# A change to a kernel

A Trainium2 kernel in raw Bass. Each change is traced through the code before it is run; then its result is given, and at the end why.

## The inputs

The reference program's inputs, by name, type and shape:

~~~text
x: float32 [64, 256, 512]
ctx_1024: float32 [64, 256, 512]
g_xattn: float32 [1]
g_ffn: float32 [1]
L0_xattn_ffn_w: float32 [512, 512]
L0_xattn_ffn_b: float32 [512]
L0_ffn_W_r: float32 [512, 512]
L0_ffn_W_k: float32 [512, 512]
L0_ffn_W_v: float32 [512, 512]
L0_ffn_mu_r: float32 [512]
L0_ffn_mu_k: float32 [512]
~~~

## The kernel

This version passes the check below. Parts that the changes do not touch are left out, as marked.

~~~python
from contextlib import ExitStack
import concourse.bass as bass
from concourse import mybir
F32 = mybir.dt.float32
F32R = mybir.dt.float32r
ALU = mybir.AluOpType
ACT = mybir.ActivationFunctionType
AX_X = mybir.AxisListType.X
P = 128
HEADS = 16
LN_EPS = 1e-5
def flamingo_block(nc, x, ctx_in, ctx_t, g_xattn, g_ffn, w_t, bias, mu, out):
    NB, T, D = x.shape
    HD = D // HEADS
    NU = T // P
    KC = D // P
    GR = P // HD
    CH = HEADS // GR
    SUMMED = 1
    assert NU == 2 and KC == 4 and GR == 4 and CH == 4 and HD == 32
    QK = 3 * HD
    ST = QK + 1
    es = ExitStack()
    with es:
        def sb(name, shape, dt=F32):
            return es.enter_context(nc.sbuf_tensor(name, shape, dt))
        def sem(name):
            return es.enter_context(nc.semaphore(name))
        o_dram = nc.dram_tensor("o_dram", [CH, GR, HD, GR, T // GR], F32, kind="Internal").ap()
        q_dram = nc.dram_tensor("q_dram", [2, CH, 2, HD, GR, T], F32, kind="Internal").ap()
        k_dram = nc.dram_tensor("k_dram", [2, CH, 2, HD, GR, T], F32, kind="Internal").ap()
        w_hi = [sb(f"w_hi{n}", [P, KC, D], F32R) for n in range(4)]
        w_lo = [sb(f"w_lo{n}", [P, KC, D], F32R) for n in range(4)]
        W_X, W_R, W_K, W_V = range(4)
# ... lines 35 to 82 left out
        bank = [es.enter_context(nc.psum_tensor(f"bank{n}", [P, 512], F32)) for n in range(8)]
# ... lines 84 to 163 left out
        def after(eng, s, value):
            if not isinstance(value, int) or value > 0:
                eng.wait_ge(s, value)
        def first_sequence(b):
            return isinstance(b, int) and b == 0
        def on(b):
            return not isinstance(b, int) or 0 <= b < NB
        def half_weight(w, n):
            return w[n // 2][:, 2 * (n % 2):2 * (n % 2) + 2, :].rearrange("p c n -> p (c n)")
        def by_tile(o, u):
            return o[:, :, P * u:P * u + P].rearrange("p k (g a) -> p k g a", g=2 * GR)
        def pipeline(eng, iteration):
            for i in range(-3, 4):
                iteration(i, i % 2)
            with eng.Fori(6, NB // 2 + 2) as pair:
                iteration(pair * 2 - 8, 0)
                iteration(pair * 2 - 7, 1)
            for i in range(NB - 4, NB + 3):
                iteration(i, i % 2)
# ... lines 183 to 185 left out
            def load_w(i, parts, when):
                if isinstance(i, int) and i == when:
                    sp.wait_ge(setup_act, 1)
                    for n in parts:
                        sp.dma_start(w_raw[n].rearrange("p (c n) -> p c n", c=2),
                                     w_t[n // 2].rearrange("(h c p) n -> h p c n", h=2, p=P)[n % 2]
                                     ).then_inc(w_loaded[n], 16)
            def load_x(b):
                if on(b):
                    after(sp, x_normed, NU * b)
                    for m in range(GR):
                        part = slice(P // 2 * (m % 2), P // 2 * (m % 2) + P // 2)
                        sp.dma_start(x_ln[part, m // 2, :],
                                     x[b].rearrange("(r m) d -> m r d", m=GR)[m]).then_inc(x_loaded, 16)
            def load_k(b):
                if on(b):
                    for g in range(GR):
                        sp.dma_start(k_raw[g:P:GR, :, :],
                                     ctx_t[b].rearrange("f (c g) t -> g f c t", g=GR)[g]).then_inc(k_loaded, 16)
# ... lines 205 to 217 left out
            def keys_written(b):
                if on(b) and not first_sequence(b):
                    sp.wait_ge(k_written, 32 * (b + 1))
            def stack_k(b, c, par):
                if on(b):
                    after(sp, st_ready, HEADS * (b - 1) + GR * c + GR)
                    if first_sequence(b) and c == 0:
                        sp.wait_ge(k_first, 32)
                    sp.dma_start(k_st[0:2 * HD, c, :, :].bitcast(F32),
                                 k_dram[par, c].rearrange("h f g t -> (h f) g t")).then_inc(k_stacked[c], 16)
                    sp.dma_start(k_st[2 * HD:QK, c, :, :].bitcast(F32), k_dram[par, c, 0]).then_inc(k_stacked[c], 16)
                    if first_sequence(b) and c == 0:
                        sp.wait_ge(k_written, 32)
            def move_m(b, c):
                if on(b):
                    sp.wait_ge(m_copied, CH * b + c + 1)
                    sp.dma_start(q_st[QK:QK + 1, c, :, :].bitcast(F32),
                                 m_t[0:GR * NU, :].bitcast(F32)).then_inc(m_moved[c % 2], 16)
            def write_o(b, c):
                if on(b):
                    sp.wait_ge(o_ready, CH * b + c + 1)
                    sp.dma_start(o_dram[c].rearrange("g f m r -> (g f) (m r)"), o_val[:, c % 2, :]).then_inc(o_written[c % 2], 16)
            def read_o(b, u):
                if on(b):
                    for half in o_written:
                        sp.wait_ge(half, 16 * (2 * b + u + 1))
                    for m in range(GR):
                        sp.dma_start(o_mv[HD * m:HD * m + HD, :, :],
                                     o_dram[2 * u:2 * u + 2, :, :, m, :].rearrange("c g f r -> f (c g) r")
                                     ).then_inc(o_moved, 16)
            def store(b, par):
                if on(b):
                    sp.wait_ge(out_ready, NU * (b + 1))
                    sp.dma_start(out[b].rearrange("(u p) d -> p u d", p=P), x1[:, par, :, :]).then_inc(stored, 16)
            def store_last(b, par):
                for u in range(NU):
                    sp.wait_ge(out_ready, NU * b + u + 1)
                    sp.dma_start(out[b, P * u:P * u + P, :], x1[:, par, u, :]).then_inc(stored, 16)
# ... lines 256 to 299 left out
            def rstd_1(b):
                if on(b):
                    pool.wait_ge(var_ready, b + 1)
                    after(pool, x_normed, NU * b)
                    nc.gpsimd.tensor_tensor(rstd[:, 0, :], ve[:, 0, :], mhalf[:, 0:1].broadcast_to([P, NU]),
                                            ALU.pow).then_inc(rstd_ready, 1)
            def rstd_2(b, u):
                if on(b):
                    pool.wait_ge(var2_ready, NU * b + u + 1)
                    after(pool, xn_ready, NU * (b - 1) + u + 1)
                    nc.gpsimd.tensor_tensor(rstd[:, 1, u:u + 1], ve[:, 1, u:u + 1], mhalf[:, 0:1],
                                            ALU.pow).then_inc(rstd2_ready, 1)
            def o_low(b, u):
                if on(b):
                    pool.wait_ge(o_hi_ready, NU * b + u + 1)
                    after(pool, z_ready, NU * (b - 1) + u + 1)
                    nc.gpsimd.tensor_tensor(by_tile(o_lo, u), o_mv[:, :, :].rearrange("p g (a k) -> p k g a", k=KC),
                                            by_tile(o_hi, u).bitcast(F32), ALU.subtract).then_inc(o_lo_ready, 1)
            def x_diff(b, u):
                if on(b):
                    pool.wait_ge(xt_ready, NU * b + u + 1)
                    after(pool, xr_hi_ready, b)
                    after(pool, xr_lo_ready, b)
                    nc.gpsimd.tensor_tensor(xd[:, :, P * u:P * u + P], xt[:, :, 1 + P * u:1 + P * u + P],
                                            xt[:, :, P * u:P * u + P], ALU.subtract).then_inc(xd_ready, 1)
            def xk_low(b, half):
                if on(b):
                    pool.wait_ge(xk_ready, 2 * b + half + 1)
                    pool.wait_ge(xk_hi_ready, 2 * b + half + 1)
                    after(pool, kt_ready, 2 * b)
                    part = slice(2 * half, 2 * half + 2)
                    nc.gpsimd.tensor_tensor(xk_lo[:, part, :], xm[:, part, :], xk_hi[:, part, :].bitcast(F32),
                                            ALU.subtract).then_inc(xk_lo_ready, 1)
            def xr_low(b):
                if on(b):
                    pool.wait_ge(xr_ready, b + 1)
                    pool.wait_ge(xr_hi_ready, b + 1)
                    after(pool, r_ready, NU * b)
                    nc.gpsimd.tensor_tensor(xr_lo[:, :, :], xd[:, :, :], xr_hi[:, :, :].bitcast(F32),
                                            ALU.subtract).then_inc(xr_lo_ready, 1)
            def ka_square(b, half):
                if on(b):
                    pool.wait_ge(kt_relued, 2 * b + half + 1)
                    part = xm[:, 2 * half:2 * half + 2, :]
                    nc.gpsimd.tensor_tensor(part, part, part, ALU.mult).then_inc(ka_ready, 1)
            def ka_low(b, half):
                if on(b):
                    pool.wait_ge(ka_ready, 2 * b + half + 1)
                    pool.wait_ge(ka_hi_ready, 2 * b + half + 1)
                    after(pool, vv_ready, NU * b)
                    nc.gpsimd.tensor_tensor(ka_lo[:, 2 * half:2 * half + 2, :], xm[:, 2 * half:2 * half + 2, :],
                                            ka_hi[:, 2 * half:2 * half + 2, :].bitcast(F32),
                                            ALU.subtract).then_inc(ka_lo_ready, 1)
# ... lines 353 to 365 left out
                ka_low(i - 2, 1)
                x_diff(i - 1, 1)
                xk_low(i - 1, 0)
                xk_low(i - 1, 1)
                o_low(i, 0)
            pipeline(pool, iteration)
        @block.scalar
        def _(act):
            act.dma_start(mu_sb[:, 0, :], mu[0]).then_inc(setup_loaded, 16)
            act.dma_start(mu_sb[:, 1, :], mu[1]).then_inc(setup_loaded, 16)
            for n, gate in enumerate((g_xattn, g_ffn)):
                act.dma_start(gates[:, n:n + 1],
                             gate.rearrange("(a n) -> a n", a=1).broadcast_to([P, 1])).then_inc(setup_loaded, 16)
            act.wait_ge(setup_pool, 2)
            nc.scalar.activation(ident_r[:, :], ident_raw, ACT.Copy).then_inc(setup_act, 1)
            act.wait_ge(setup_ones, 1)
            act.wait_ge(setup_loaded, 64)
            nc.scalar.activation(tg[:, :], gates[:, :], ACT.Tanh).then_inc(setup_act, 1)
            def split_high(i, n, when):
                if isinstance(i, int) and i == when:
                    act.wait_ge(w_loaded[n], 16)
                    nc.scalar.activation(half_weight(w_hi, n), w_raw[n], ACT.Copy).then_inc(w_hi_ready, 1)
            def weights_split(i):
                if isinstance(i, int) and i == 1:
                    act.wait_ge(w_lo_ready, 8)
            def load_x1(b, par):
                if on(b):
                    after(act, stored, 16 * (b - 1))
                    act.dma_start(x1[:, par, :, :], x[b].rearrange("(u p) d -> p u d", p=P)).then_inc(x1_loaded, 16)
            def load_v(b, part):
                if on(b) and not first_sequence(b):
                    after(act, pv_ready, CH * (b - 1) + 3 + part)
                    act.dma_start(v_pos[:, :, v_cols[part]],
                                  ctx_in[b].rearrange("(v p) d -> p v d", p=P)[:, :, v_cols[part]]
                                  ).then_inc(v_loaded[part], 16)
            def load_first_v(i):
                if isinstance(i, int) and i == -1:
                    act.dma_start(b_all[:, :],
                                  bias.rearrange("(a n) -> a n", a=1).broadcast_to([P, D])).then_inc(bias_loaded, 16)
                    for part in range(2):
                        act.dma_start(v_pos[:, :, v_cols[part]],
                                      ctx_in[0].rearrange("(v p) d -> p v d", p=P)[:, :, v_cols[part]]
                                      ).then_inc(v_loaded[part], 16)
            def write_q(b, par):
                if on(b):
                    act.wait_ge(q_hi_ready, b + 1)
                    act.wait_ge(q_lo_ready, b + 1)
                    groups = slice(0, CH)
                    if first_sequence(b):
                        groups = slice(1, CH)
                        for half, tile in enumerate((q_high, q_raw)):
                            act.dma_start(q_dram[par, 0, half].rearrange("f g t -> (f g) t"),
                                          tile[:, 0, :]).then_inc(q_first, 16)
                    for half, tile in enumerate((q_high, q_raw)):
                        act.dma_start(q_dram[par, groups, half].rearrange("c f g t -> (f g) c t"),
                                      tile[:, groups, :]).then_inc(q_written, 16)
            def stack_q(b, c, par):
                if on(b):
                    if first_sequence(b) and c == 0:
                        act.wait_ge(q_first, 32)
                    else:
                        act.wait_ge(q_written, 32 * (b + 1))
                    act.dma_start(q_st[0:HD, c, :, :].bitcast(F32), q_dram[par, c, 0]).then_inc(q_stacked[c], 16)
                    act.dma_start(q_st[HD:QK, c, :, :].bitcast(F32),
                                  q_dram[par, c].rearrange("h f g t -> (h f) g t")).then_inc(q_stacked[c], 16)
            def relu_v(b, part):
                if on(b):
                    act.wait_ge(v_loaded[part], 16 * (b + 1))
                    nc.scalar.activation(v_pos[:, :, v_cols[part]], v_pos[:, :, v_cols[part]],
                                         ACT.Relu).then_inc(v_ready, 1)
            def q_copy(b, u):
                if on(b):
                    act.wait_ge(q_turned, NU * b + u + 1)
                    after(act, q_written, 32 * b)
                    nc.scalar.activation(q_raw[:, :, P * u:P * u + P],
                                         tp_bank[:, :].rearrange("p (c t) -> p c t", c=CH),
                                         ACT.Relu).then_inc(q_copied, 1)
            def q_halve(b):
                if on(b):
                    act.wait_ge(q_copied, NU * (b + 1))
                    nc.scalar.activation(q_high[:, :, :].bitcast(F32R), q_raw[:, :, :], ACT.Copy).then_inc(q_hi_ready, 1)
            def k_halve(b):
                if on(b):
                    act.wait_ge(k_loaded, 16 * GR * (b + 1))
                    after(act, k_written, 32 * b)
                    nc.scalar.activation(k_high[:, :, :].bitcast(F32R), k_raw[:, :, :], ACT.Relu).then_inc(k_hi_ready, 1)
            def exponent(b, n):
                if on(b):
                    act.wait_ge(st_ready, HEADS * b + n + 1)
                    if isinstance(b, int) and b == 0 and n == GR:
                        act.wait_ge(w_lo_ready, 2)
                    if n % GR == 0:
                        after(act, pv_ready, CH * b + n // GR - 1)
                    nc.scalar.activation(probs[:, n // GR % 2, n % GR, :, :].rearrange("p v t -> p (v t)"),
                                         st_bank[n % 2][:, :], ACT.Exp).then_inc(exp_ready, 1)
            def sum_exp(b, n):
                if on(b):
                    act.wait_ge(s_maxed, HEADS * b + n + 1)
                    g = n % GR
                    if g == 0:
                        after(act, rsum_ready, b)
                    for u in range(NU):
                        scores = s_bank[n % 2][:, T * u:T * u + T]
                        last = nc.scalar.activation(scores, scores, ACT.Exp,
                                                    bias=m_nat[:, SUMMED % 2, g, u:u + 1].bitcast(F32),
                                                    accum_out=den[:, NU * g + u:NU * g + u + 1])
                    last.then_inc(s_summed, 1)
            def o_high(b, u):
                if on(b):
                    act.wait_ge(o_moved, 16 * GR * (NU * b + u + 1))
                    after(act, z_ready, NU * (b - 1) + u + 1)
                    nc.scalar.activation(by_tile(o_hi, u), o_mv[:, :, :].rearrange("p g (a k) -> p k g a", k=KC),
                                         ACT.Copy).then_inc(o_hi_ready, 1)
            def z_relu(b, u):
                if on(b):
                    act.wait_ge(z_ready, NU * b + u + 1)
                    after(act, xn_turned, NU * (b - 1) + u + 1)
                    nc.scalar.activation(xn[:, u, :], dense_bank[u][:, :], ACT.Relu).then_inc(z_relued, 1)
            def xt_copy(b, u):
                if on(b):
                    act.wait_ge(xn_turned, NU * b + u + 1)
                    after(act, xr_ready, b)
                    nc.scalar.activation(xt[:, :, 1 + P * u:1 + P * u + P],
                                         tp_bank[:, :].rearrange("p (c t) -> p c t", c=KC),
                                         ACT.Copy).then_inc(xt_ready, 1)
            def xk_high(b, half):
                if on(b):
                    act.wait_ge(xk_ready, 2 * b + half + 1)
                    after(act, kt_ready, 2 * b)
                    part = slice(2 * half, 2 * half + 2)
                    nc.scalar.activation(xk_hi[:, part, :], xm[:, part, :], ACT.Copy).then_inc(xk_hi_ready, 1)
            def xr_high(b):
                if on(b):
                    act.wait_ge(xr_ready, b + 1)
                    after(act, r_ready, NU * b)
                    nc.scalar.activation(xr_hi[:, :, :], xd[:, :, :], ACT.Copy).then_inc(xr_hi_ready, 1)
            def kt_relu(b, half):
                if on(b):
                    act.wait_ge(kt_ready, 2 * b + half + 1)
                    act.wait_ge(xk_lo_ready, 2 * b + 2)
                    nc.scalar.activation(xm[:, 2 * half:2 * half + 2, :].rearrange("p c t -> p (c t)"),
                                         dense_bank[half][:, :], ACT.Relu).then_inc(kt_relued, 1)
            def set_bias(b, u):
                if on(b):
                    if isinstance(b, int) and b == 0:
                        act.wait_ge(banks_marked, u + 1)
                        act.wait_ge(bias_loaded, 16)
                    if on(b - 1):
                        act.wait_ge(kt_relued, 2 * (b - 1) + u + 1)
                    nc.scalar.activation(dense_bank[u][:, :], b_all[:, :], ACT.Copy).then_inc(bias_set, 1)
            def ka_high(b, half):
                if on(b):
                    act.wait_ge(ka_ready, 2 * b + half + 1)
                    after(act, vv_ready, NU * b)
                    nc.scalar.activation(ka_hi[:, 2 * half:2 * half + 2, :], xm[:, 2 * half:2 * half + 2, :],
                                         ACT.Copy).then_inc(ka_hi_ready, 1)
            def r_tanh(b, u):
                if on(b):
                    act.wait_ge(r_ready, NU * b + u + 1)
                    after(act, out_ready, NU * (b - 1) + u + 1)
                    nc.scalar.activation(th[:, u, :], dense_bank[u][:, :], ACT.Tanh,
                                         scale=0.5).then_inc(th_ready, 1)
            def iteration(i, par):
                weights_split(i)
                stack_q(i, 3, par)
                if isinstance(i, int) and i == NB + 1:
                    xr_high(i - 2)
                exponent(i, 0)
                sum_exp(i, 6)
                exponent(i, 1)
                sum_exp(i, 7)
                exponent(i, 2)
                kt_relu(i - 2, 0)
                load_v(i, 1)
                set_bias(i - 1, 0)
                exponent(i, 3)
                relu_v(i, 0)
                stack_q(i + 1, 0, 1 - par)
                exponent(i, 4)
                load_x1(i - 1, 1 - par)
                kt_relu(i - 2, 1)
                set_bias(i - 1, 1)
                o_high(i - 1, 1)
                exponent(i, 5)
                if not (isinstance(i, int) and i == NB + 1):
                    xr_high(i - 2)
                split_high(i, 0, -2)
                exponent(i, 6)
                split_high(i, 1, -2)
                z_relu(i - 1, 0)
                q_copy(i + 2, 0)
                exponent(i, 7)
                stack_q(i + 1, 1, 1 - par)
                load_first_v(i)
                split_high(i, 5, -1)
                exponent(i, 8)
                ka_high(i - 2, 0)
                z_relu(i - 1, 1)
                q_copy(i + 2, 1)
                ka_high(i - 2, 1)
                exponent(i, 9)
                xt_copy(i - 1, 0)
                q_halve(i + 2)
                exponent(i, 10)
                r_tanh(i - 2, 0)
                xt_copy(i - 1, 1)
                k_halve(i + 2)
                exponent(i, 11)
                relu_v(i, 1)
                stack_q(i + 1, 2, 1 - par)
                split_high(i, 6, -1)
                split_high(i, 7, -1)
                exponent(i, 12)
                xk_high(i - 1, 0)
                r_tanh(i - 2, 1)
                exponent(i, 13)
                write_q(i + 2, par)
                xk_high(i - 1, 1)
                sum_exp(i + 1, 4)
                exponent(i, 14)
                load_v(i + 1, 0)
                exponent(i, 15)
                sum_exp(i + 1, 5)
                o_high(i, 0)
                split_high(i, 2, -2)
                split_high(i, 3, -2)
                split_high(i, 4, -2)
            pipeline(act, iteration)
        @block.vector
        def _(dve):
            nc.vector.memset(ones_r[:, :].bitcast(F32), 1.0)
            nc.vector.memset(mhalf[:, :], -0.5)
            nc.vector.memset(xt[:, :, 0:1], 0.0)
            nc.vector.memset(k_st[QK:P, :, :, :].bitcast(F32), 1.0).then_inc(setup_ones, 1)
            def split_low(i, n, when):
                if isinstance(i, int) and i == when:
                    dve.wait_ge(w_hi_ready, n + 1)
                    nc.vector.tensor_tensor(half_weight(w_lo, n), w_raw[n], half_weight(w_hi, n).bitcast(F32),
                                            ALU.subtract).then_inc(w_lo_ready, 1)
            def stats_1(b):
                if on(b):
                    dve.wait_ge(x_loaded, 16 * GR * (b + 1))
                    for u in range(NU):
                        last = nc.vector.bn_stats(st6[:, 0, u, :], x_ln[:, u, :])
                    last.then_inc(stat1, 1)
                    dve.wait_ge(stat1, b + 1)
                    nc.vector.memset(carrier[:, :], 0.0)
                    for u in range(NU):
                        last = nc.vector.bn_aggr(mv[:, 0, u, :], st6[:, 0, u, :])
                    last.then_inc(mv1, 1)
                    dve.wait_ge(mv1, b + 1)
                    after(dve, rstd_ready, b)
                    nc.vector.tensor_scalar(ve[:, 0, :], mv[:, 0, :, 1], LN_EPS, float(HD), ALU.add, ALU.mult).then_inc(var_ready, 1)
            def norm_1(b):
                if on(b):
                    dve.wait_ge(rstd_ready, b + 1)
                    after(dve, q_turned, NU * b)
                    for u in range(NU):
                        nc.vector.tensor_scalar(q_nat[:, u, :, :].rearrange("p c (f g) -> p c g f", g=GR),
                                                x_ln[:, u, :].rearrange("p (c g f) -> p c g f", c=CH, g=GR),
                                                mv[:, 0, u, 0:1], rstd[:, 0, u:u + 1],
                                                ALU.subtract, ALU.mult).then_inc(x_normed, 1)
            def q_low(b):
                if on(b):
                    dve.wait_ge(q_hi_ready, b + 1)
                    nc.vector.tensor_tensor(q_raw[:, :, :].bitcast(F32R), q_raw[:, :, :], q_high[:, :, :],
                                            ALU.subtract).then_inc(q_lo_ready, 1)
            def k_low(b):
                if on(b):
                    dve.wait_ge(k_hi_ready, b + 1)
                    nc.vector.scalar_tensor_tensor(out=k_raw[:, :, :].bitcast(F32R), in0=k_raw[:, :, :], scalar=0.0,
                                                   in1=k_high[:, :, :], op0=ALU.max,
                                                   op1=ALU.subtract).then_inc(k_lo_ready, 1)
            def head_max(b, n):
                if on(b):
                    dve.wait_ge(s_ready, HEADS * b + n + 1)
                    c = n // GR
                    if n % GR == 0:
                        after(dve, m_turned, CH * b + c - 1)
                    nc.vector.tensor_reduce(m_nat[:, c % 2, n % GR, :],
                                            s_bank[n % 2][:, :].rearrange("p (u y) -> p u y", u=NU),
                                            AX_X, ALU.max, negate=True).then_inc(s_maxed, 1)
            def copy_m(b, c):
                if on(b):
                    dve.wait_ge(m_turned, CH * b + c + 1)
                    after(dve, m_moved[(c + 1) % 2], 16 * (2 * b + (c + 1) // 2))
                    nc.vector.tensor_copy(m_t[0:GR * NU, :], tp_bank[0:GR * NU, 0:P]).then_inc(m_copied, 1)
            def norm_o(b, c):
                if on(b):
                    dve.wait_ge(pv_ready, CH * b + c + 1)
                    after(dve, o_written[c % 2], 16 * (2 * b + c // 2))
                    if c % 2 == 1:
                        after(dve, o_lo_ready, NU * b + c // 2)
                    if c == SUMMED:
                        nc.vector.tensor_copy(o_val[:, c % 2, :], pv_bank[:, T:2 * T]).then_inc(rden_ready, 1)
                    else:
                        nc.vector.reciprocal(o_val[:, c % 2, :], pv_bank[:, T:2 * T]).then_inc(rden_ready, 1)
                    dve.wait_ge(rden_ready, CH * b + c + 1)
                    nc.vector.tensor_tensor(o_val[:, c % 2, :], pv_bank[:, 0:T], o_val[:, c % 2, :],
                                            ALU.mult).then_inc(o_ready, 1)
            def invert(b):
                if on(b):
                    dve.wait_ge(s_summed, GR * (b + 1))
                    nc.vector.reciprocal(rden[:, :], den[:, :]).then_inc(rsum_ready, 1)
                    dve.wait_ge(rsum_ready, b + 1)
                    after(dve, o_written[SUMMED % 2], 16 * 2 * b)
                    nc.vector.tensor_copy(o_val[:, SUMMED % 2, :].rearrange("p (u g f) -> p u g f", u=NU, g=GR),
                                          rden[:, :].rearrange("p (g u a) -> p u g a", u=NU, a=1
                                                               ).broadcast_to([P, NU, GR, HD])).then_inc(rsum_spread, 1)
            def add_x(b, u, par):
                if on(b):
                    dve.wait_ge(z_relued, NU * b + u + 1)
                    dve.wait_ge(x1_loaded, 16 * (b + 1))
                    nc.vector.scalar_tensor_tensor(out=x1[:, par, u, :], in0=xn[:, u, :], scalar=tg[:, 0:1],
                                                   in1=x1[:, par, u, :], op0=ALU.mult, op1=ALU.add).then_inc(x1_ready, 1)
                    dve.wait_ge(x1_ready, NU * b + u + 1)
                    nc.vector.bn_stats(st6[:, 1, u, :], x1[:, par, u, :]).then_inc(stat2, 1)
                    dve.wait_ge(stat2, NU * b + u + 1)
                    nc.vector.memset(carrier[:, :], 0.0)
                    nc.vector.bn_aggr(mv[:, 1, u, :], st6[:, 1, u, :]).then_inc(mv2, 1)
                    dve.wait_ge(mv2, NU * b + u + 1)
                    after(dve, rstd2_ready, NU * (b - 1) + u + 1)
                    nc.vector.tensor_scalar(ve[:, 1, u:u + 1], mv[:, 1, u, 1:2], LN_EPS, None,
                                            ALU.add).then_inc(var2_ready, 1)
            def norm_2(b, u, par):
                if on(b):
                    dve.wait_ge(rstd2_ready, NU * b + u + 1)
                    nc.vector.tensor_scalar(xn[:, u, :], x1[:, par, u, :], mv[:, 1, u, 0:1], rstd[:, 1, u:u + 1],
                                            ALU.subtract, ALU.mult).then_inc(xn_ready, 1)
            def mix_k(b):
                if on(b):
                    dve.wait_ge(xd_ready, NU * (b + 1))
                    after(dve, ka_lo_ready, 2 * b)
                    for half in range(2):
                        for c in (2 * half, 2 * half + 1):
                            last = nc.vector.scalar_tensor_tensor(out=xm[:, c, :], in0=xd[:, c, :],
                                                                  scalar=mu_sb[:, 1, c:c + 1], in1=xt[:, c, 0:T],
                                                                  op0=ALU.mult, op1=ALU.add)
                        last.then_inc(xk_ready, 1)
            def mix_r(b):
                if on(b):
                    dve.wait_ge(xk_ready, 2 * (b + 1))
                    for c in range(KC):
                        last = nc.vector.scalar_tensor_tensor(out=xd[:, c, :], in0=xd[:, c, :], scalar=mu_sb[:, 0, c:c + 1],
                                                              in1=xt[:, c, 0:T], op0=ALU.mult, op1=ALU.add)
                    last.then_inc(xr_ready, 1)
            def finish(b, u, par):
                if on(b):
                    dve.wait_ge(vv_ready, NU * b + u + 1)
                    dve.wait_ge(th_ready, NU * b + u + 1)
                    nc.vector.scalar_tensor_tensor(out=th[:, u, :], in0=th[:, u, :], scalar=1.0,
                                                   in1=dense_bank[u][:, :], op0=ALU.add, op1=ALU.mult).then_inc(y_ready, 1)
                    dve.wait_ge(y_ready, NU * b + u + 1)
                    nc.vector.scalar_tensor_tensor(out=x1[:, par, u, :], in0=th[:, u, :], scalar=tgh[:, 0:1],
                                                   in1=x1[:, par, u, :], op0=ALU.mult, op1=ALU.add).then_inc(out_ready, 1)
            def iteration(i, par):
                head_max(i, 7)
                finish(i - 3, 1, 1 - par)
                copy_m(i, 1)
                norm_o(i - 1, 3)
                if not (isinstance(i, int) and i == NB + 1):
                    mix_r(i - 2)
                head_max(i, 8)
                head_max(i, 9)
                stats_1(i + 2)
                head_max(i, 10)
                invert(i)
                head_max(i, 11)
                norm_1(i + 2)
                split_low(i, 0, -2)
                split_low(i, 1, -2)
                split_low(i, 4, -1)
                split_low(i, 5, -1)
                head_max(i, 12)
                copy_m(i, 2)
                norm_o(i, 0)
                head_max(i, 13)
                head_max(i, 14)
                add_x(i - 1, 0, 1 - par)
                head_max(i, 15)
                norm_2(i - 1, 0, 1 - par)
                add_x(i - 1, 1, 1 - par)
                copy_m(i, 3)
                norm_2(i - 1, 1, 1 - par)
                head_max(i + 1, 0)
                norm_o(i, 1)
                head_max(i + 1, 1)
                q_low(i + 2)
                head_max(i + 1, 2)
                mix_k(i - 1)
                if isinstance(i, int) and i == NB:
                    mix_r(i - 1)
                head_max(i + 1, 3)
                copy_m(i + 1, 0)
                k_low(i + 2)
                head_max(i + 1, 4)
                finish(i - 2, 0, par)
                head_max(i + 1, 5)
                norm_o(i, 2)
                head_max(i + 1, 6)
                split_low(i, 2, -2)
                split_low(i, 3, -2)
                split_low(i, 6, -1)
                split_low(i, 7, -1)
            dve.wait_ge(setup_act, 2)
            nc.vector.tensor_scalar(tgh[:, :], tg[:, 1:2], 0.5, None, ALU.mult).then_inc(setup_dve, 1)
            dve.wait_ge(setup_dve, 1)
            pipeline(dve, iteration)
        @block.tensor
        def _(pe):
            pe.wait_ge(setup_act, 1)
            pe.wait_ge(setup_ones, 1)
            def weights_split(i):
                if isinstance(i, int) and i == 1:
                    pe.wait_ge(w_hi_ready, 8)
                    pe.wait_ge(w_lo_ready, 8)
                    for u in range(NU):
                        nc.tensor.matmul(dense_bank[u][:, :], ident_r[:, :], w_hi[W_X][:, 0, :],
                                         start=True, stop=True).then_inc(banks_marked, 1)
            def freed(*copies):
                for s, b, per, k in copies:
                    if on(b):
                        after(pe, s, b * per + k)
                        break
            def turn_q(b, u, *users):
                if on(b):
                    pe.wait_ge(x_normed, NU * b + u + 1)
                    freed(*users)
                    for c in range(CH):
                        mm = nc.tensor.transpose(tp_bank[:, P * c:P * c + P], q_nat[:, u, c, :],
                                                 ident_r[:, :].bitcast(F32))
                    mm.then_inc(q_turned, 1)
            def turn_m(b, c, *users):
                if on(b):
                    pe.wait_ge(s_maxed, HEADS * b + GR * c + GR)
                    freed(*users)
                    nc.tensor.transpose(tp_bank[0:GR * NU, 0:P].bitcast(F32R),
                                        m_nat[:, c % 2, :, :].rearrange("p g u -> p (g u)"),
                                        ident_r[:, :]).then_inc(m_turned, 1)
            def turn_xn(b, u, *users):
                if on(b):
                    pe.wait_ge(xn_ready, NU * b + u + 1)
                    freed(*users)
                    for c in range(KC):
                        mm = nc.tensor.transpose(tp_bank[:, P * c:P * c + P], xn[:, u, P * c:P * c + P],
                                                 ident_r[:, :].bitcast(F32))
                    mm.then_inc(xn_turned, 1)
            def scores(b, n):
                if on(b):
                    c, g = n // GR, n % GR
                    if g == 0:
                        pe.wait_ge(q_stacked[c], 32 * (b + 1))
                        pe.wait_ge(k_stacked[c], 32 * (b + 1))
                    if SUMMED * GR <= n - 2 < SUMMED * GR + GR:
                        pe.wait_ge(s_summed, GR * b + n - 1 - SUMMED * GR)
                    else:
                        after(pe, s_maxed, HEADS * b + n - 1)
                    for u in range(NU):
                        mm = nc.tensor.matmul(s_bank[n % 2][:, T * u:T * u + T], q_st[0:QK, c, g, P * u:P * u + P],
                                              k_st[0:QK, c, g, :], start=True, stop=True)
                    mm.then_inc(s_ready, 1)
            def shifted_scores(b, n):
                if on(b):
                    c, g = n // GR, n % GR
                    if g == 0:
                        pe.wait_ge(m_moved[c % 2], 16 * (2 * b + c // 2 + 1))
                    after(pe, exp_ready, HEADS * b + n - 1)
                    for v in range(NU):
                        mm = nc.tensor.matmul(st_bank[n % 2][:, T * v:T * v + T], k_st[0:ST, c, g, P * v:P * v + P],
                                              q_st[0:ST, c, g, :], start=True, stop=True)
                    mm.then_inc(st_ready, 1)
            def values(b, c):
                if on(b):
                    pe.wait_ge(exp_ready, HEADS * b + GR * c + GR)
                    pe.wait_ge(v_ready, 2 * b + 1 + c // 3)
                    after(pe, o_ready, CH * b + c)
                    for v in range(NU):
                        for g in range(GR):
                            h = GR * c + g
                            nc.tensor.matmul(pv_bank[HD * g:HD * g + HD, 0:T], v_pos[:, v, HD * h:HD * h + HD],
                                             probs[:, c % 2, g, v, :], start=(v == 0), stop=(v == NU - 1))
            def denominators(b, c):
                if on(b):
                    after(pe, o_ready, CH * b + c)
                    sums = [[probs[:, c % 2, g, v, :] for g in range(GR)] for v in range(NU)]
                    for n, per_head in enumerate(sums):
                        for g, moving in enumerate(per_head):
                            mm = nc.tensor.matmul(pv_bank[HD * g:HD * g + HD, T:2 * T], ones_r[:, 0:HD].bitcast(F32),
                                                  moving, start=(n == 0), stop=(n == len(sums) - 1))
                    mm.then_inc(pv_ready, 1)
            def turn_rden(b):
                if on(b):
                    pe.wait_ge(rsum_spread, b + 1)
                    after(pe, o_ready, CH * b + SUMMED)
                    for u in range(NU):
                        mm = nc.tensor.transpose(pv_bank[:, T + P * u:T + P * u + P], o_val[:, SUMMED % 2, P * u:P * u + P],
                                                 ident_r[:, :].bitcast(F32))
                    mm.then_inc(pv_ready, 1)
            def product(dst, lhs, rhs, first, last):
                for n, (a, c) in enumerate(((0, 0), (1, 0), (0, 1))):
                    mm = nc.tensor.matmul(dst, lhs[a], rhs[c], start=first and n == 0, stop=last and n == 2,
                                          skip_group_check=True)
                return mm
            def project(b, u, part):
                if on(b):
                    if part == 0:
                        pe.wait_ge(bias_set, NU * b + u + 1)
                        pe.wait_ge(o_hi_ready, NU * b + u + 1)
                        pe.wait_ge(o_lo_ready, NU * b + u + 1)
                    rows = slice(P * u, P * u + P)
                    mm = product(dense_bank[u][:, :], (o_hi[:, part, rows], o_lo[:, part, rows]),
                                 (w_hi[W_X][:, part, :], w_lo[W_X][:, part, :]), False, part == KC - 1)
                    if part == KC - 1:
                        mm.then_inc(z_ready, 1)
            def receptance(b, u, part, *users):
                if on(b):
                    if part == 0:
                        freed(*users)
                        pe.wait_ge(xr_hi_ready, b + 1)
                        pe.wait_ge(xr_lo_ready, b + 1)
                    rows = slice(P * u, P * u + P)
                    mm = product(dense_bank[u][:, :], (xr_hi[:, part, rows], xr_lo[:, part, rows]),
                                 (w_hi[W_R][:, part, :], w_lo[W_R][:, part, :]), part == 0, part == KC - 1)
                    if part == KC - 1:
                        mm.then_inc(r_ready, 1)
            def key(b, half, part, *users):
                if on(b):
                    if part == 0:
                        freed(*users)
                    if half == 0 and part < 2:
                        pe.wait_ge(xk_hi_ready, 2 * b + part + 1)
                        pe.wait_ge(xk_lo_ready, 2 * b + part + 1)
                    m = part // 2
                    n = 2 * half + m
                    cols = slice(P * n, P * n + P)
                    for kc in (2 * (part % 2), 2 * (part % 2) + 1):
                        mm = product(dense_bank[half][:, T * m:T * m + T],
                                     (w_hi[W_K][:, kc, cols], w_lo[W_K][:, kc, cols]),
                                     (xk_hi[:, kc, :], xk_lo[:, kc, :]), m == 0 and kc == 0, kc == KC - 1)
                    if part == 3:
                        mm.then_inc(kt_ready, 1)
            def value(b, u, part, *users):
                if on(b):
                    if part == 0:
                        freed(*users)
                    if part % 2 == 0:
                        pe.wait_ge(ka_hi_ready, 2 * b + part // 2 + 1)
                        pe.wait_ge(ka_lo_ready, 2 * b + part // 2 + 1)
                    rows = slice(P * u, P * u + P)
                    mm = product(dense_bank[u][:, :], (ka_hi[:, part, rows], ka_lo[:, part, rows]),
                                 (w_hi[W_V][:, part, :], w_lo[W_V][:, part, :]), part == 0, part == KC - 1)
                    if part == KC - 1:
                        mm.then_inc(vv_ready, 1)
            def iteration(i, par):
                def dense(q, part):
                    b1, b2, u = i - 1, i - 2, q % 2
                    if q < 2:
                        key(b2, u, part, (y_ready, i - 3, NU, u + 1), (z_relued, b2, NU, u + 1))
                    elif q < 4:
                        project(b1, u, part)
                    elif q < 6:
                        receptance(b2, u, part, (z_relued, b1, NU, u + 1), (kt_relued, b2, 2, u + 1))
                    else:
                        value(b2, u, part, (th_ready, b2, NU, u + 1))
                turns = [("m", i, 1), ("m", i, 2), ("q", i + 2, 0), ("q", i + 2, 1),
                         ("x", i - 1, 0), ("m", i, 3), ("x", i - 1, 1), ("m", i + 1, 0)]
                def copy_of(kind, b, n):
                    if kind == "q":
                        return q_copied, b, NU, n + 1
                    if kind == "m":
                        return m_copied, b, CH, n + 1
                    return xt_ready, b, NU, n + 1
                def turn(n):
                    kind, b, part = turns[n]
                    users = [copy_of(*t) for t in reversed(turns[:n])]
                    users += [copy_of(t[0], t[1] - 1, t[2]) for t in reversed(turns)]
                    if kind == "q":
                        turn_q(b, part, *users)
                    elif kind == "m":
                        turn_m(b, part, *users)
                    else:
                        turn_xn(b, part, *users)
                shifted_scores(i, 0)
                weights_split(i)
                scores(i, 7)
                dense(0, 0)
                values(i - 1, 3)
                turn(0)
                denominators(i - 1, 3)
                dense(0, 1)
                shifted_scores(i, 1)
                dense(0, 2)
                scores(i, 8)
                dense(0, 3)
                shifted_scores(i, 2)
                scores(i, 9)
                dense(1, 0)
                dense(1, 1)
                shifted_scores(i, 3)
                dense(1, 2)
                scores(i, 10)
                dense(1, 3)
                shifted_scores(i, 4)
                dense(2, 0)
# ... lines 970 to 1029 left out
def kernel(**inputs):
# ... lines 1031 to 1053 left out
    h = {name: nc.dram_tensor(name + "_dram", a.shape, mybir.dt.from_np(a.dtype), kind="ExternalInput").ap()
         for name, a in arrays.items()}
    out = nc.dram_tensor("out_dram", x.shape, mybir.dt.from_np(x.dtype), kind="ExternalOutput").ap()
# ... lines 1057 to 1061 left out
~~~

## The check

Each version is built for the chip and then run in the instruction-level simulator with its race detector on. The run must end, and the outputs must be finite and agree with the reference within bounds. A version can fail by a data race, a semaphore race, a deadlock, NaN or inf, wrong values, a read of memory that it has not written, or a refusal by the build. The simulator fills memory that was never written with NaN and refuses most reads of bytes that still belong to an earlier tile.

## Change 1, to the kernel above

~~~diff
--- before.py
+++ after.py
@@ -563,6 +563,8 @@
                 z_relu(i - 1, 1)
                 q_copy(i + 2, 1)
                 ka_high(i - 2, 1)
+                split_high(i, 6, 0)
+                split_high(i, 7, 0)
                 exponent(i, 9)
                 xt_copy(i - 1, 0)
                 q_halve(i + 2)
@@ -573,8 +575,6 @@
                 exponent(i, 11)
                 relu_v(i, 1)
                 stack_q(i + 1, 2, 1 - par)
-                split_high(i, 6, -1)
-                split_high(i, 7, -1)
                 exponent(i, 12)
                 xk_high(i - 1, 0)
                 r_tanh(i - 2, 1)
@@ -765,8 +765,8 @@
                 head_max(i + 1, 6)
                 split_low(i, 2, -2)
                 split_low(i, 3, -2)
-                split_low(i, 6, -1)
-                split_low(i, 7, -1)
+                split_low(i, 6, 0)
+                split_low(i, 7, 0)
             dve.wait_ge(setup_act, 2)
             nc.vector.tensor_scalar(tgh[:, :], tg[:, 1:2], 0.5, None, ALU.mult).then_inc(setup_dve, 1)
             dve.wait_ge(setup_dve, 1)
~~~

### Trace

1. The hunks in order.
 - ACT `iteration`: `split_high(i, 6, 0)` and `split_high(i, 7, 0)` are added between `ka_high(i - 2, 1)` and `exponent(i, 9)`. They touch w_raw[6..7], w_hi[3], w_loaded[6..7] and w_hi_ready.
 - ACT: the `-1` calls for 6 and 7, before `exponent(i, 12)`, are removed.
 - DVE: `split_low` of 6 and 7 changes `when` from -1 to 0 at the end of the iteration. It touches w_raw[6..7], w_hi[3], w_lo[3] and w_lo_ready.

2. Do the calls still run exactly once? `pipeline` unrolls i = -3..3, so i = 0 is a Python int. `isinstance(i, int) and i == when` holds once for each call. The Fori body passes register expressions and emits nothing. The tail starts at NB-4; the loop from 6 to NB//2+2 starts at i = 4 and gives way to the tail at NB-4, so a non-empty loop leaves the tail above 0. Eight increments remain on each semaphore.

3. Semaphore counting. ACT order is 0, 1 and then 2, 3, 4 at i=-2, 5 at i=-1, and 6, 7 at i=0. DVE order is 0, 1, 2, 3 at i=-2, 4, 5 at i=-1, and 6, 7 at i=0. `dve.wait_ge(w_hi_ready, n + 1)` asks for 7 and 8, which only the seventh and eighth copies supply. Only ACT increments it, on a strict FIFO, so the counts keep their meaning.

4. Who reads w_hi[3] and w_lo[3] first? `half_weight(w, 6)` is w[3] chunks 0..1, and 7 is chunks 2..3. They serve W_V, read by `value(i - 2, ...)`, whose first live trip is i = 2. PE at i = 1 runs `pe.wait_ge(w_hi_ready, 8)` and `pe.wait_ge(w_lo_ready, 8)`. Those two lines close that read.

5. Can the wait for 8 at i = 1 become a cycle? ACT begins iteration 1 with `act.wait_ge(w_lo_ready, 8)`. DVE supplies 7 and 8 after `head_max(1, 6)` and `norm_o(0, 2)`.
 - head_max(1,6) needs s_ready 23. `scores(1, 6)` must lie in PE iteration 0, since `scores(i, 7)` is near the start of iteration 1. It needs s_summed >= 4+6-1-4 = 5, which is sum_exp(1,4), issued by ACT in iteration 0.
 - norm_o(0,2) needs pv_ready 3. `values(0, 2)` needs exp_ready 12, from exponent(0,11), and v_ready 1, both in ACT iteration 0.
 - PE issues shifted_scores(1,0) before blocking on 8, and that feeds nothing DVE needs at the end of iteration 0.
 The PE middle lines are left out, but the printed dependencies all point back to iteration 0.

6. Can ACT at i = 0 stall on `act.wait_ge(w_loaded[6], 16)`? `load_w` waits only for setup_act, and its call site is in the left-out SP iteration. The old ACT code needed it at i=-1, so the later request waits on nothing new. DVE's added wait for w_hi_ready 7 needs ACT past `q_copy(2, 1)`, which needs turn_q(2,1) and hence x_normed 6, from `norm_1(2)` earlier in DVE iteration 0. No cycle.

7. Lifetime of w_raw[6..7] is now extended through iteration 0. Their backing is in the left-out lines 35 to 82. Does another buffer over those bytes come alive at i = 0? Evidence of aliasing is the wait `act.wait_ge(w_lo_ready, 2)` before exponent(0,4): probs slot 1 is 4*2*256 fp32 = 8 KiB, exactly two 4 KiB raw halves, 0 and 1. That wait does not involve 6 or 7.

8. Candidates first written at i = 1 or later: x1 by `load_x1(0)`, xn by `z_relu(0, 0)`, xm and xd through xt_copy(0), x_diff and mix_k, and th at i = 2. ACT issues load_x1(0) and z_relu(0,0) after its wait for 8. x_diff needs xt_ready from the same ACT stream, also after the wait. DVE writes of xm follow xd_ready and its own split_low.

9. Candidates written at i = 0: probs slot 0, o_val, den, o_mv, o_hi and o_lo. Probs slot 0 is written by exponent(0,0), whose chain goes back to copy_m(0,0) at DVE i=-1, ahead of even the old position of split_low 6, so overlap there would not have been ordered before. o_mv, o_hi and o_lo formerly came after split_low 7 in DVE order through o_ready, without an explicit w_lo_ready wait. Overlap with them would now be a race. The declarations are unseen; the explicit waits at exponent(0,4) and i = 1 suggest shared bytes are guarded by w_lo_ready directly. This stays the open risk.

10. Operand legality is unchanged: same ACT Copy and DVE subtract in SBUF. Neighbours ka_high(-2,1) emits nothing and exponent(0,9) touches probs and st_bank only, both distinct from w_hi[3].

11. Forecast: counts, first reads and progress all close. The riskiest access is the late read of w_raw[6..7] against the next owner of its bytes, covered for owners starting at i = 1 by `act.wait_ge(w_lo_ready, 8)`. A race through an i = 0 owner is possible but not shown by any printed line. A pass is expected.

Verdict before the run: it passes the check (chance of passing: 77 in 100).

### Result

The version passed the check. It also gave the right result on a Trainium2 chip.

## Why change 1 passed

A near version deadlocked:

~~~text
DeadlockException: Deadlock detected!
simulate(): machine quiescent with 28 timeline(s) still parked — deadlock:
  core 0 I-109: parked on SemWait { wait: SyncWait { sync_type: semaphore, id: 151, ant_name: Some("m_copied"), wait_mode: sem_ge_imm, wait_value: Some(3), wait_reg: None }, receive_overhead_ns: 0 }
  core 0 I-1407: parked on SemWait { wait: SyncWait { sync_type: semaphore, id: 131, ant_name: Some("q_turned"), wait_mode: sem_ge_imm, wait_value: Some(5), wait_reg: None }, receive_overhead_ns: 4 }
[cut]
~~~

From that version to this one:

~~~diff
--- before.py
+++ after.py
@@ -737,6 +737,4 @@
                 split_low(i, 4, -1)
                 split_low(i, 5, -1)
-                split_low(i, 6, 0)
-                split_low(i, 7, 0)
                 head_max(i, 12)
                 copy_m(i, 2)
@@ -768,4 +766,6 @@
                 split_low(i, 2, -2)
                 split_low(i, 3, -2)
+                split_low(i, 6, 0)
+                split_low(i, 7, 0)
             dve.wait_ge(setup_act, 2)
             nc.vector.tensor_scalar(tgh[:, :], tg[:, 1:2], 0.5, None, ALU.mult).then_inc(setup_dve, 1)
~~~

The most fragile place is where DVE waits for the two late high halves. At i = 0, `split_low(i, 6, 0)` waits for `w_hi_ready` 7. ACT supplies it only after `exponent(0, 8)`, `q_copy(2, 0)` and `q_copy(2, 1)`.

In the near version, both late `split_low` calls stood before `head_max(i, 12)` and `copy_m(i, 2)`. `q_copy(2, 0)` needs `q_turned` 5, exactly the value on which I-1407 is parked. PE's `turn_q(2, 0)` must first pass `freed` with `m_copied` 3. `copy_m(0, 2)` makes that third increment, but it sat behind DVE's wait. The cycle is DVE, ACT, PE, DVE. I-109 is parked on `m_copied` 3; that is likely `move_m(0, 2)` on SP or this PE wait, as the message names no engine. `shifted_scores(0, 8)` also depends on that copy, through `m_moved`.

Here the calls follow `head_max(i + 1, 6)`, so `copy_m(i, 2)` comes earlier in DVE's stream and the cycle is open. PE needs `w_lo_ready` 8 only at i = 1, before `value(0, ...)` at i = 2. The deciding rule comes from the code: a wait must not stand in an in-order stream ahead of the increment on which its own supplier depends.

The trace in hindsight. The forecast was right. Steps 4, 5 and 6 decided it: PE's waits for 8 cover the first use (step 4), and ACT and DVE can both reach the late pair (steps 5 and 6). Step 6 is incomplete: it followed `q_copy(2, 1)` to `x_normed` 6 but left out `m_copied` 3, demanded by `turn_q(2, 0)` and supplied by `copy_m(0, 2)`; that is the dependency the near run exposes. Steps 5, 6, 7 and 9 rested partly on left-out PE or SP lines or buffer declarations. The pass leaves the doubt of step 9 without a reported race on `w_raw[6..7]` in this run, but does not show their layout.

To carry over. When a one-off producer and consumer pair is moved later across two in-order engine streams, follow everything ahead of the producer back through the third engine. Check that no increment it needs stands behind the consumer's new wait.
